# A change to a kernel

A Trainium2 kernel in raw Bass. Each change is traced through the code before it is run; then its result is given, and at the end why.

## The inputs

The reference program's inputs, by name, type and shape:

~~~text
x: float32 [64, 64, 1024]
cond_128: float32 [64, 128]
fside_S_0: float32 [64]
L0_cond_weight: float32 [64, 16, 9]
L0_cond_c_weight: float32 [64, 128]
L0_ffn_kernel: float32 [1024, 1024]
L0_ffn_bias: float32 [1024]
~~~

## The kernel

This version passes the check below.

~~~python
from contextlib import ExitStack
import concourse.bass as bass
from concourse import mybir
ALU = mybir.AluOpType
ACT = mybir.ActivationFunctionType
F32 = mybir.dt.float32
F32R = mybir.dt.float32r
BF16 = mybir.dt.bfloat16
I16 = mybir.dt.int16
AX_X = mybir.AxisListType.X
P = 128
N, C, L = 64, 64, 1024
GROUPS, TAPS, C_DIM = 4, 9, 128
CG = C // GROUPS
Q = P // CG
BLOCKS = L // Q
WIN = BLOCKS + 1
PAD = TAPS // 2
NS = P // CG
TILES = N // NS * GROUPS
F = 1024
HALF = 512
NH = HALF // BLOCKS
JH = HALF // P
TINY = 2.0 ** -126
LAG = (2, 4)
TAIL = LAG[1] + 1
XWIN, XSPLIT, LEVELS, YRING, ORING, RSRING = 4, 3, 6, 5, 5, 8
KB = F // P
K_INT = 4
ACT_K = (1, 3)
DVE_K = (0, 2, 4, 5, 6, 7)
WARM = 2
LAST = TILES - 1
def build(nc, xw, xr, wt, cond_t, cw_t, cond_bias, ker, bias, out):
    with ExitStack() as ctx:
        def sb(name, shape, dt):
            return ctx.enter_context(nc.sbuf_tensor(name, shape, dt))
        def ps(name, shape, dt=F32):
            return ctx.enter_context(nc.psum_tensor(name, shape, dt))
        def sem(name):
            return ctx.enter_context(nc.semaphore(name))
        ident = sb("ident", [P, P], F32)
        ident_b = sb("ident_b", [P, P], BF16)
        ones = sb("ones", [P, P], F32)
        mask = sb("mask", [P, NS], F32)
        same = sb("same", [P, CG], F32)
        same_b = sb("same_b", [P, Q, CG], F32)
        warm = sb("warm", [P, 2], F32)
        select = sb("select", [P, N], F32R)
        w_raw = sb("w_raw", [P, 2, Q, GROUPS, CG], F32)
        w_hi = sb("w_hi", [P, 2, GROUPS, Q, CG], F32R)
        w_lo = sb("w_lo", [P, 2, GROUPS, Q, CG], F32R)
        condt = sb("condt", [C_DIM, N], F32)
        cond2 = sb("cond2", [C_DIM, 2, N], F32)
        cwt = sb("cwt", [C_DIM, C], F32)
        cbias = sb("cbias", [1, C], F32)
        ctx_r = sb("ctx_r", [P, C], F32R)
        ctx2 = sb("ctx2", [P, GROUPS, Q, CG], F32R)
        k_raw = sb("k_raw", [P, KB, Q * P], F32)
        k_max = sb("k_max", [P, KB], F32)
        k_scale = sb("k_scale", [P, KB], F32)
        k_inv = sb("k_inv", [P, KB], F32)
        k_int = sb("k_int", [P, K_INT, Q * P], I16)
        k_scale_b = sb("k_scale_b", [P, F], F32)
        kq = sb("kq", [P, Q, F], BF16)
        b_row = sb("b_row", [P, F], F32)
        b_stat = sb("b_stat", [P, 4], F32)
        b_int = sb("b_int", [P, F], I16)
        bq = sb("bq", [P, F], F32)
        xwin = sb("xwin", [P, XWIN, NS * WIN], F32)
        x_hi = sb("x_hi", [P, XSPLIT, NS, WIN], F32R)
        x_lo = sb("x_lo", [P, XSPLIT, NS, WIN], F32R)
        col_max = sb("col_max", [P, 2, NS, Q], F32)
        scale8 = sb("scale8", [P, 2, NS], F32)
        inv8 = sb("inv8", [P, 2, NS], F32)
        picked = sb("picked", [P, 2, NS], F32)
        row_scale = sb("row_scale", [P, RSRING], F32)
        a_int = sb("a_int", [P, 2, NS * BLOCKS], I16)
        a_t = sb("a_t", [P, LEVELS, Q, NS, CG], BF16)
        y = sb("y", [P, YRING, F], F32)
        y_max = sb("y_max", [P, 2], F32)
        y_scale = sb("y_scale", [P, 2], F32)
        y_inv = sb("y_inv", [P, 2], F32)
        y_int = sb("y_int", [P, 2, F], I16)
        o_sb = sb("o_sb", [P, ORING, F], F32)
        conv_ps = ps("conv_ps", [P, 2, 2, HALF])
        dense_ps = ps("dense_ps", [P, 2, HALF])
        small_ps = ps("small_ps", [P, HALF])
        spread_ps = small_ps[:, 0:NS * Q]
        cmax_ps = small_ps[:, NS * Q:NS * Q + NS]
        rmax_ps = small_ps[:, NS * Q + NS:NS * Q + 2 * NS]
        turn_ps = ps("turn_ps", [P, NS, P], I16)
        s = {name: sem(name) for name in (
            "cond_in", "b_in", "ones_made", "ident_made", "ident_b_made", "warm_made",
            "mask_made", "same_made", "same_b_made", "select_made", "cond_made", "ctx_mm",
            "ctx_rounded", "ctx_made", "w_hi_made", "w_lo_made",
            "k_max_made", "k_scale_made", "k_inv_made", "k_rounded_dve", "k_rounded_act",
            "k_turned", "k_taken", "b_max_made", "b_scale_made", "b_inv_made",
            "b_rounded", "b_made",
            "hi_made", "lo_made", "conv_made", "col_max_made", "col_max_masked",
            "max_spread", "row_max_made", "scale_made", "picked_made", "inv_made", "a_rounded", "a_rounded_dve", "a_turned",
            "a_made", "dense_made0", "dense_made1", "scaled0", "scaled1", "biased0", "biased1",
            "y_max_made", "y_scale_made", "y_inv_made", "y_rounded", "y_dequantised", "o_made", "last_rounded", "last_made")}
        w_in = [sem(f"w_in{i}") for i in range(2)]
        xwin_in = [sem(f"xwin_in{i}") for i in range(XWIN)]
        k_in = [sem(f"k_in{i}") for i in range(KB // 2)]
        x_in = [sem(f"x_in{i}") for i in range(ORING)]
        stored = [sem(f"stored{i}") for i in range(ORING)]
        def conv_cols(at):
            return conv_ps[:, at].rearrange("p h (n b) -> p (h n) b", b=BLOCKS)
        block = ctx.enter_context(nc.Block())
        def wait(eng, name, value):
            if value > 0:
                eng.wait_ge(s[name] if isinstance(name, str) else name, value)
        def there(t):
            return 0 <= t < TILES
        def half(h):
            return slice(h * HALF, (h + 1) * HALF)
        def nth(t, ring):
            return 16 * (t // ring + 1)
        def k_bank(user):
            return dense_ps[:, user % 2 if user < 5 else 1, :]
        K_USERS = (0, 1, 2, 3, "scale0", 4, 5, 6, 7, "scale1")
        def k_taken_of(what):
            return K_USERS.index(what) + 1 if what in K_USERS else 0
        @block.sync
        def _(sp):
            def load_k(pair):
                sp.dma_start(k_raw[:, 2 * pair:2 * pair + 2, :],
                             ker[2 * pair:2 * pair + 2].rearrange("f p d -> p f d")
                             ).then_inc(k_in[pair], 16)
            def load_xwin(t):
                wait(sp, "lo_made", t - XWIN + 1)
                sp.dma_start(xwin[:, t % XWIN, :], xw[t]).then_inc(xwin_in[t % XWIN], 16)
            for ch in range(2):
                sp.dma_start(w_raw[:, ch].rearrange("p q g o -> p (q g o)"), wt[ch]
                             ).then_inc(w_in[ch], 16)
            load_xwin(0)
            load_k(0)
            load_k(1)
            load_xwin(1)
            load_k(2)
            load_k(3)
            load_xwin(2)
            sp.dma_start(b_row[:], bias.partition_broadcast(P)).then_inc(s["b_in"], 16)
            load_xwin(3)
            def load_x(t):
                at = t % ORING
                if t >= ORING:
                    sp.wait_ge(stored[at], nth(t - ORING, ORING))
                sp.dma_start(o_sb[:, at, :], xr[t]).then_inc(x_in[at], 16)
            def store(t):
                sp.wait_ge(s["o_made"], t + 1)
                sp.dma_start(out[t], o_sb[:, t % ORING, :]).then_inc(stored[t % ORING], 16)
            def store_last():
                for h in range(2):
                    sp.wait_ge(s["last_made"], h + 1)
                    sp.dma_start(out[LAST][:, half(h)], o_sb[:, LAST % ORING, half(h)]
                                 ).then_inc(stored[LAST % ORING], 16)
            for k in range(1, TILES + TAIL + 1):
                if XWIN <= k + XWIN - 1 < TILES:
                    load_xwin(k + XWIN - 1)
                if there(k - TAIL + 2):
                    load_x(k - TAIL + 2)
                if 0 <= k - TAIL - 1 < LAST:
                    store(k - TAIL - 1)
            store_last()
            for at in range(ORING):
                sp.wait_ge(stored[at], nth(LAST - (LAST - at) % ORING, ORING)
                           + 16 * (at == LAST % ORING))
        @block.gpsimd
        def _(pool):
            pool.memset(ones[:], 1.0).then_inc(s["ones_made"], 1)
            pool.wait_ge(s["ones_made"], 1)
            pool.affine_select(out=ident[:], in_=ones[:], compare_op=ALU.is_equal, fill=0.0,
                               base=0, pattern=[[-1, P]], channel_multiplier=1
                               ).then_inc(s["ident_made"], 1)
            def split_w(ch):
                pool.wait_ge(s["w_hi_made"], ch + 1)
                pool.tensor_tensor(w_lo[:, ch], w_raw[:, ch].rearrange("p q g o -> p g q o"),
                                   w_hi[:, ch].bitcast(F32), ALU.subtract
                                   ).then_inc(s["w_lo_made"], 1)
            def split(t):
                wait(pool, "hi_made", t + 1)
                wait(pool, "conv_made", t - XSPLIT + 1)
                at = t % XSPLIT
                pool.tensor_tensor(x_lo[:, at].rearrange("p n b -> p (n b)"),
                                   xwin[:, t % XWIN, :],
                                   x_hi[:, at].bitcast(F32).rearrange("p n b -> p (n b)"),
                                   ALU.subtract).then_inc(s["lo_made"], 1)
            def add_x(t):
                at = t % ORING
                wait(pool, "y_dequantised", t + 1)
                pool.wait_ge(x_in[at], nth(t, ORING))
                pool.tensor_tensor(o_sb[:, at, :], y[:, t % YRING, :], o_sb[:, at, :], ALU.add
                                   ).then_inc(s["o_made"], 1)
            for ch in range(2):
                split_w(ch)
            for t in range(2):
                split(t)
            for k in range(TILES + TAIL):
                if there(k + 2):
                    split(k + 2)
                if 0 <= k - TAIL < LAST:
                    add_x(k - TAIL)
        @block.scalar
        def _(act):
            act.dma_start(condt[:], cond_t).then_inc(s["cond_in"], 16)
            act.dma_start(cwt[:], cw_t).then_inc(s["cond_in"], 16)
            act.dma_start(cbias[:], cond_bias.unsqueeze(0)).then_inc(s["cond_in"], 16)
            act.wait_ge(s["ones_made"], 1)
            act.activation(warm[:], ones[:, 0:2], ACT.Copy, scale=ones[:, 2:3]
                           ).then_inc(s["warm_made"], 1)
            act.wait_ge(s["ident_made"], 1)
            act.copy(ident_b[:], ident[:]).then_inc(s["ident_b_made"], 1)
            for part in range(2):
                rows = slice(part * N, (part + 1) * N)
                act.copy(select[rows, :], ident[rows, rows]).then_inc(s["select_made"], 1)
            act.wait_ge(s["cond_in"], 48)
            act.copy(cond2[:], condt[:].unsqueeze(1).to_broadcast([C_DIM, 2, N])
                     ).then_inc(s["cond_made"], 1)
            for ch in range(2):
                act.wait_ge(w_in[ch], 16)
                act.copy(w_hi[:, ch], w_raw[:, ch].rearrange("p q g o -> p g q o")
                         ).then_inc(s["w_hi_made"], 1)
            def round_x(t):
                wait(act, xwin_in[t % XWIN], nth(t, XWIN))
                wait(act, "conv_made", t - XSPLIT + 1)
                wait(act, "lo_made", t - XSPLIT + 1)
                act.copy(x_hi[:, t % XSPLIT].rearrange("p n b -> p (n b)"),
                         xwin[:, t % XWIN, :]).then_inc(s["hi_made"], 1)
            def k_round(fb):
                act.wait_ge(s["k_inv_made"], fb // 2 + 1)
                act.activation(k_int[:, fb % K_INT], k_raw[:, fb, :], ACT.Copy,
                               scale=k_inv[:, fb:fb + 1]).then_inc(s["k_rounded_act"], 1)
            def k_take(user):
                act.wait_ge(s["k_turned"], user + 1)
                what = K_USERS[user]
                if what in ("scale0", "scale1"):
                    ins = act.copy(k_scale_b[:, half(int(what[-1]))], k_bank(user))
                else:
                    ins = act.copy(kq[:, :, what * P:(what + 1) * P],
                                   k_bank(user).bitcast(I16).rearrange("b (q f) -> b q f", q=Q))
                ins.then_inc(s["k_taken"], 1)
            def bias_levels():
                act.wait_ge(s["b_inv_made"], 1)
                act.activation(b_int[:], b_row[:], ACT.Copy, scale=b_stat[:, 2:3]
                               ).then_inc(s["b_rounded"], 1)
                act.wait_ge(s["b_rounded"], 1)
                act.activation(bq[:], b_int[:], ACT.Copy, scale=b_stat[:, 1:2]
                               ).then_inc(s["b_made"], 1)
            def take_levels(t):
                wait(act, "a_turned", t + 1)
                wait(act, "dense_made0", t - LEVELS + 1)
                wait(act, "dense_made1", t - LEVELS + 1)
                act.copy(a_t[:, t % LEVELS].rearrange("b q j o -> b j q o"),
                         turn_ps[:].rearrange("b j (q o) -> b j q o", q=Q)
                         ).then_inc(s["a_made"], 1)
            def round_levels(t):
                at = t % 2
                wait(act, "inv_made", t + 1)
                wait(act, "a_turned", t - 1)
                for n in range(NS // 2, NS):
                    ins = act.activation(a_int[:, at, n * BLOCKS:(n + 1) * BLOCKS],
                                         conv_cols(at)[:, n, :], ACT.Copy,
                                         scale=inv8[:, at, n:n + 1])
                ins.then_inc(s["a_rounded"], 1)
            def quantise(t):
                wait(act, "y_inv_made", t + 1)
                wait(act, "y_dequantised", t - 1)
                act.activation(y_int[:, t % 2], y[:, t % YRING, :], ACT.Copy,
                               scale=y_inv[:, t % 2:t % 2 + 1]).then_inc(s["y_rounded"], 1)
                wait(act, "y_rounded", t + 1)
                act.activation(y[:, t % YRING, :], y_int[:, t % 2], ACT.Copy,
                               scale=y_scale[:, t % 2:t % 2 + 1]).then_inc(s["y_dequantised"], 1)
            def quantise_last():
                at = LAST % 2
                wait(act, "y_inv_made", LAST + 1)
                wait(act, "y_dequantised", LAST - 1)
                for h in range(2):
                    act.activation(y_int[:, at, half(h)], y[:, LAST % YRING, half(h)], ACT.Copy,
                                   scale=y_inv[:, at:at + 1]).then_inc(s["last_rounded"], 1)
            round_x(0)
            k_round(1)
            k_take(0)
            k_take(1)
            round_x(1)
            for k in range(TILES + TAIL - 1):
                if k == 2:
                    take_levels(1)
                    k_take(5)
                    k_take(6)
                    round_x(4)
                    bias_levels()
                elif k == 3:
                    k_take(7)
                    k_take(8)
                    take_levels(2)
                    round_x(5)
                else:
                    if k == 4:
                        k_take(9)
                    if there(k - 1):
                        take_levels(k - 1)
                    if there(k + 2):
                        round_x(k + 2)
                if k == 0:
                    k_round(3)
                    k_take(2)
                    k_take(3)
                    k_take(4)
                if there(k - TAIL):
                    quantise(k - TAIL)
                if there(k):
                    round_levels(k)
            quantise_last()
        @block.tensor
        def _(pe):
            def warm_up():
                for i in range(WARM):
                    pe.matmul(dense_ps[:, 1, :].rearrange("p (i f) -> p i f", f=P), ident[:],
                              ident[:].unsqueeze(1).to_broadcast([P, JH, P]),
                              start=True, stop=True)
            pe.wait_ge(s["ident_made"], 1)
            warm_up()
            pe.wait_ge(s["cond_made"], 1)
            pe.matmul(small_ps[:, 0:C], cond2[:].rearrange("d p n -> d (p n)"), cwt[:],
                      start=True, stop=False)
            pe.matmul(small_ps[:, 0:C], ones[0:1, :], cbias[:], start=False, stop=True
                      ).then_inc(s["ctx_mm"], 1)
            warm_up()
            def conv(t):
                at, g, n0 = t % 2, t % GROUPS, t // GROUPS * NS
                x_at = t % XSPLIT
                wait(pe, "a_rounded_dve", t - 1)
                wait(pe, "a_rounded", t - 1)
                wait(pe, "hi_made", t + 1)
                for hs in range(2):
                    ns = slice(n0 + hs * NH, n0 + (hs + 1) * NH)
                    mm = pe.matmul(
                        conv_ps[:, at, hs, :].rearrange("p (n b) -> p n b", n=NH),
                        ctx2[:, g].rearrange("k q o -> k (q o)"),
                        select[:, ns].unsqueeze(2).to_broadcast([P, NH, BLOCKS]),
                        start=True, stop=False, skip_group_check=True)
                for x, w in ((x_hi, w_hi), (x_hi, w_lo), (x_lo, w_hi)):
                    if x is x_lo:
                        wait(pe, "lo_made", t + 1)
                    for ch in range(2):
                        for hs in range(2):
                            mm = pe.matmul(
                                conv_ps[:, at, hs, :].rearrange("p (n b) -> p n b", n=NH),
                                w[:, ch, g].rearrange("p q o -> p (q o)"),
                                x[:, x_at, hs * NH:(hs + 1) * NH, ch:ch + BLOCKS],
                                start=False, stop=False, skip_group_check=True)
                mm.then_inc(s["conv_made"], 1)
            def spread_max(t):
                wait(pe, "col_max_masked", t + 1)
                if t == 0:
                    pe.wait_ge(s["same_b_made"], 1)
                pe.matmul(spread_ps, same_b[:].rearrange("p q o -> p (q o)"),
                          col_max[:, t % 2].rearrange("p n q -> p (n q)"),
                          start=True, stop=True).then_inc(s["max_spread"], 1)
            def turn_levels(t):
                wait(pe, "a_rounded_dve", t + 1)
                wait(pe, "a_rounded", t + 1)
                wait(pe, "a_made", t)
                for j in range(NS):
                    mm = pe.transpose(turn_ps[:, j, :].bitcast(BF16),
                                      a_int[:, t % 2, j * BLOCKS:(j + 1) * BLOCKS].bitcast(BF16),
                                      ident_b[:])
                mm.then_inc(s["a_turned"], 1)
            def dense(t, h):
                wait(pe, "a_made", t + 1)
                wait(pe, f"biased{h}", t)
                if t == 0:
                    pe.wait_ge(s["k_taken"], k_taken_of(f"scale{h}"))
                for q in range(Q):
                    mm = pe.matmul(dense_ps[:, h, :],
                                   a_t[:, t % LEVELS, q].rearrange("b j o -> b (j o)"),
                                   kq[:, q, half(h)], start=(q == 0), stop=(q == Q - 1))
                mm.then_inc(s[f"dense_made{h}"], 1)
            def k_turn(user):
                wait(pe, "k_taken", user if user > 5 else user - 1)
                what = K_USERS[user]
                if what in ("scale0", "scale1"):
                    h = int(what[-1])
                    pe.wait_ge(s["k_inv_made"], 2 * (h + 1))
                    for j in range(JH):
                        f = h * JH + j
                        mm = pe.matmul(k_bank(user)[:, j * P:(j + 1) * P],
                                       k_scale[:, f:f + 1].to_broadcast([P, P]), ident[:],
                                       start=True, stop=True)
                else:
                    if what in ACT_K:
                        pe.wait_ge(s["k_rounded_act"], ACT_K.index(what) + 1)
                    else:
                        pe.wait_ge(s["k_rounded_dve"], DVE_K.index(what) + 1)
                    for q in range(Q):
                        mm = pe.transpose(
                            k_bank(user).bitcast(BF16)[:, q * P:(q + 1) * P],
                            k_int[:, what % K_INT, q * P:(q + 1) * P].bitcast(BF16), ident_b[:])
                mm.then_inc(s["k_turned"], 1)
            pe.wait_ge(s["ident_b_made"], 1)
            pe.wait_ge(s["w_lo_made"], 2)
            pe.wait_ge(s["select_made"], 2)
            pe.wait_ge(s["ctx_made"], 2)
            def k_turns(first, last):
                for user in range(first, last + 1):
                    k_turn(user)
            for k in range(TILES + LAG[1]):
                if k == 4:
                    k_turn(9)
                if there(k):
                    conv(k)
                if k == 0:
                    k_turns(0, 1)
                if k == 1:
                    k_turns(2, 4)
                if k == 3:
                    k_turns(7, 8)
                if k in (2, 3, TILES):
                    dense(k - LAG[0], 0)
                    if k == TILES:
                        dense(k - LAG[1], 1)
                    turn_levels(k - 1)
                    if k == 2:
                        k_turns(5, 6)
                    if there(k):
                        spread_max(k)
                elif k == 1:
                    spread_max(k)
                    turn_levels(k - 1)
                else:
                    if there(k - 1):
                        turn_levels(k - 1)
                    if there(k - LAG[0]):
                        dense(k - LAG[0], 0)
                    if there(k):
                        spread_max(k)
                    if there(k - LAG[1]):
                        dense(k - LAG[1], 1)
        @block.vector
        def _(dve):
            dve.wait_ge(s["ident_made"], 1)
            dve.tensor_reduce(mask[:], ident[:].rearrange("p (q o) -> p q o", q=Q), AX_X, ALU.add
                              ).then_inc(s["mask_made"], 1)
            dve.tensor_reduce(same[:], ident[:].rearrange("p (q o) -> p o q", q=Q), AX_X, ALU.add
                              ).then_inc(s["same_made"], 1)
            dve.wait_ge(s["same_made"], 1)
            dve.tensor_copy(same_b[:], same[:].unsqueeze(1).to_broadcast([P, Q, CG])
                            ).then_inc(s["same_b_made"], 1)
            dve.wait_ge(s["ctx_mm"], 1)
            dve.tensor_copy(ctx_r[:], small_ps[:, 0:C]).then_inc(s["ctx_rounded"], 1)
            dve.wait_ge(s["ctx_rounded"], 1)
            dve.tensor_copy(ctx2[0:N], ctx_r[0:N].bitcast(F32).rearrange("k (g o) -> k g o", g=GROUPS)
                            .unsqueeze(2).to_broadcast([N, GROUPS, Q, CG])
                            ).then_inc(s["ctx_made"], 1)
            dve.tensor_tensor(
                ctx2[N:P],
                small_ps[N:P, 0:C].rearrange("k (g o) -> k g o", g=GROUPS)
                .unsqueeze(2).to_broadcast([N, GROUPS, Q, CG]),
                ctx_r[N:P].bitcast(F32).rearrange("k (g o) -> k g o", g=GROUPS)
                .unsqueeze(2).to_broadcast([N, GROUPS, Q, CG]), ALU.subtract
                ).then_inc(s["ctx_made"], 1)
            def k_levels(pair):
                fs = slice(2 * pair, 2 * pair + 2)
                dve.wait_ge(k_in[pair], 16)
                dve.tensor_reduce(k_max[:, fs], k_raw[:, fs, :], AX_X, ALU.max,
                                  apply_absolute_value=True).then_inc(s["k_max_made"], 1)
                dve.wait_ge(s["k_max_made"], pair + 1)
                dve.tensor_scalar(k_scale[:, fs], k_max[:, fs], 1.0 / 127, TINY, ALU.mult,
                                  ALU.max).then_inc(s["k_scale_made"], 1)
                dve.wait_ge(s["k_scale_made"], pair + 1)
                dve.reciprocal(k_inv[:, fs], k_scale[:, fs]).then_inc(s["k_inv_made"], 1)
                dve.wait_ge(s["k_inv_made"], pair + 1)
                for fb in (2 * pair, 2 * pair + 1):
                    if fb in DVE_K:
                        wait(dve, "k_taken", k_taken_of(fb - K_INT))
                        dve.tensor_scalar(k_int[:, fb % K_INT], k_raw[:, fb, :],
                                          k_inv[:, fb:fb + 1], None, ALU.mult
                                          ).then_inc(s["k_rounded_dve"], 1)
            def bias_scale():
                dve.wait_ge(s["b_in"], 16)
                dve.tensor_reduce(b_stat[:, 0:1], b_row[:], AX_X, ALU.max,
                                  apply_absolute_value=True).then_inc(s["b_max_made"], 1)
                dve.wait_ge(s["b_max_made"], 1)
                dve.tensor_scalar(b_stat[:, 1:2], b_stat[:, 0:1], 1.0 / 32767, TINY, ALU.mult,
                                  ALU.max).then_inc(s["b_scale_made"], 1)
                dve.wait_ge(s["b_scale_made"], 1)
                dve.reciprocal(b_stat[:, 2:3], b_stat[:, 1:2]).then_inc(s["b_inv_made"], 1)
            def scale_half(t, h):
                wait(dve, f"dense_made{h}", t + 1)
                dve.scalar_tensor_tensor(out=dense_ps[:, h, :], in0=dense_ps[:, h, :],
                                         scalar=row_scale[:, t % RSRING:t % RSRING + 1],
                                         in1=k_scale_b[:, half(h)],
                                         op0=ALU.mult, op1=ALU.mult).then_inc(s[f"scaled{h}"], 1)
            def add_bias(t, h):
                wait(dve, f"scaled{h}", t + 1)
                wait(dve, "b_made", 1)
                wait(dve, "o_made", t - YRING + 1)
                dve.tensor_tensor(y[:, t % YRING, half(h)], dense_ps[:, h, :], bq[:, half(h)],
                                  ALU.add).then_inc(s[f"biased{h}"], 1)
            def column_max(t):
                wait(dve, "conv_made", t + 1)
                dve.tensor_reduce(cmax_ps,
                                  conv_ps[:, t % 2].rearrange("p h (n b) -> p (h n) b", b=BLOCKS),
                                  AX_X, ALU.max, apply_absolute_value=True
                                  ).then_inc(s["col_max_made"], 1)
                wait(dve, "col_max_made", t + 1)
                wait(dve, "max_spread", t - 1)
                if t == 0:
                    dve.wait_ge(s["mask_made"], 1)
                dve.tensor_tensor(col_max[:, t % 2], cmax_ps.unsqueeze(2).to_broadcast([P, NS, Q]),
                                  mask[:].unsqueeze(1).to_broadcast([P, NS, Q]), ALU.mult
                                  ).then_inc(s["col_max_masked"], 1)
            def levels(t):
                at, r_at = t % 2, t % RSRING
                wait(dve, "max_spread", t + 1)
                dve.tensor_reduce(rmax_ps, spread_ps.rearrange("p (n q) -> p n q", q=Q),
                                  AX_X, ALU.max).then_inc(s["row_max_made"], 1)
                wait(dve, "row_max_made", t + 1)
                dve.tensor_scalar(scale8[:, at], rmax_ps, 1.0 / 127, TINY, ALU.mult,
                                  ALU.max).then_inc(s["scale_made"], 1)
                wait(dve, "scaled1", t - RSRING + 1)
                dve.tensor_tensor_reduce(out=picked[:, at], in0=rmax_ps, in1=mask[:],
                                         scale=1.0 / 127, scalar=0.0, op0=ALU.mult, op1=ALU.add,
                                         accum_out=row_scale[:, r_at:r_at + 1]
                                         ).then_inc(s["picked_made"], 1)
                wait(dve, "scale_made", t + 1)
                dve.reciprocal(inv8[:, at], scale8[:, at]).then_inc(s["inv_made"], 1)
                wait(dve, "inv_made", t + 1)
                wait(dve, "a_turned", t - 1)
                half_n = NS // 2
                dve.tensor_tensor(a_int[:, at, 0:HALF].rearrange("p (n b) -> p n b", b=BLOCKS),
                                  conv_cols(at)[:, 0:half_n, :],
                                  inv8[:, at, 0:half_n].unsqueeze(2)
                                  .to_broadcast([P, half_n, BLOCKS]), ALU.mult
                                  ).then_inc(s["a_rounded_dve"], 1)
            def out_scale(t):
                at = slice(t % 2, t % 2 + 1)
                wait(dve, "biased0", t + 1)
                wait(dve, "biased1", t + 1)
                dve.tensor_reduce(y_max[:, at], y[:, t % YRING, :], AX_X, ALU.max,
                                  apply_absolute_value=True).then_inc(s["y_max_made"], 1)
                wait(dve, "y_max_made", t + 1)
                wait(dve, "y_dequantised", t - 1)
                dve.tensor_scalar(y_scale[:, at], y_max[:, at], 1.0 / 127, TINY, ALU.mult,
                                  ALU.max).then_inc(s["y_scale_made"], 1)
                wait(dve, "y_scale_made", t + 1)
                dve.reciprocal(y_inv[:, at], y_scale[:, at]).then_inc(s["y_inv_made"], 1)
            def add_x_last():
                at, o_at = LAST % 2, LAST % ORING
                dve.wait_ge(x_in[o_at], nth(LAST, ORING))
                for h in range(2):
                    dve.wait_ge(s["last_rounded"], h + 1)
                    dve.scalar_tensor_tensor(out=o_sb[:, o_at, half(h)], in0=y_int[:, at, half(h)],
                                             scalar=y_scale[:, at:at + 1],
                                             in1=o_sb[:, o_at, half(h)],
                                             op0=ALU.mult, op1=ALU.add
                                             ).then_inc(s["last_made"], 1)
            k_levels(0)
            for k in range(TILES + TAIL):
                if there(k):
                    column_max(k)
                if k < 3:
                    k_levels(1 + k)
                if there(k - TAIL):
                    out_scale(k - TAIL)
                if there(k - LAG[0]):
                    scale_half(k - LAG[0], 0)
                if there(k):
                    levels(k)
                if k == 1:
                    bias_scale()
                if there(k - LAG[0]):
                    add_bias(k - LAG[0], 0)
                if there(k - LAG[1]):
                    scale_half(k - LAG[1], 1)
                    add_bias(k - LAG[1], 1)
            add_x_last()
def kernel(x, cond_128, fside_S_0, L0_cond_weight, L0_cond_c_weight, L0_ffn_kernel, L0_ffn_bias):
    import numpy as np
    import concourse.bacc as bacc
    from concourse.bass_utils import run_bass_kernel_spmd
    x = np.asarray(x).reshape(N // NS, NS, GROUPS, CG, L)
    padded = np.pad(x, ((0, 0),) * 4 + ((PAD, PAD),))
    windows = padded.reshape(N // NS, NS, GROUPS, CG, WIN, Q)[..., ::-1].transpose(0, 2, 5, 3, 1, 4)
    taps = np.asarray(L0_cond_weight).reshape(GROUPS, CG, CG, TAPS)[..., ::-1].transpose(2, 3, 0, 1)
    taps = np.pad(taps.reshape(CG, TAPS, C), ((0, 0), (Q - 1, Q - 1), (0, 0)))
    toeplitz = np.stack([np.stack([taps[:, Q * (1 - ch) + u:Q * (1 - ch) + u + Q]
                                   for u in range(Q)]) for ch in range(2)])
    turned = np.asarray(L0_ffn_kernel).reshape(P, Q, KB, P).transpose(2, 3, 1, 0)
    arrays = {
        "x_windows": windows.reshape(TILES, P, NS * WIN),
        "x_rows": x.transpose(0, 2, 1, 3, 4).reshape(TILES, P, L),
        "taps": toeplitz.reshape(2, P, Q * C),
        "cond_t": np.asarray(cond_128).T,
        "c_weight_t": np.asarray(L0_cond_c_weight).T,
        "cond_bias": np.asarray(fside_S_0),
        "ffn_kernel": turned.reshape(KB, P, Q * P),
        "ffn_bias": np.asarray(L0_ffn_bias),
    }
    arrays = {k: np.ascontiguousarray(v) for k, v in arrays.items()}
    nc = bacc.Bacc("TRN2", target_bir_lowering=False, num_devices=1)
    args = [nc.dram_tensor(k, v.shape, mybir.dt.from_np(v.dtype), kind="ExternalInput").ap()
            for k, v in arrays.items()]
    out = nc.dram_tensor("out", (TILES, P, F), F32, kind="ExternalOutput").ap()
    build(nc, *args, out)
    got = run_bass_kernel_spmd(nc, [arrays], core_ids=[0]).results[0]["out"]
    return np.ascontiguousarray(got.reshape(N // NS, GROUPS, NS, CG, F).transpose(0, 2, 1, 3, 4)
                                ).reshape(N, C, F)
~~~

## The check

Each version is built for the chip and then run in the instruction-level simulator with its race detector on. The run must end, and the outputs must be finite and agree with the reference within bounds. A version can fail by a data race, a semaphore race, a deadlock, NaN or inf, wrong values, a read of memory that it has not written, or a refusal by the build. The simulator fills memory that was never written with NaN and refuses most reads of bytes that still belong to an earlier tile.

## Change 1, to the kernel above

~~~diff
--- before.py
+++ after.py
@@ -31,6 +31,7 @@
 ACT_K = (1, 3)
 DVE_K = (0, 2, 4, 5, 6, 7)
 WARM = 2
+DVE_N = 2
 LAST = TILES - 1
 def build(nc, xw, xr, wt, cond_t, cw_t, cond_bias, ker, bias, out):
     with ExitStack() as ctx:
@@ -77,6 +78,7 @@
         picked = sb("picked", [P, 2, NS], F32)
         row_scale = sb("row_scale", [P, RSRING], F32)
         a_int = sb("a_int", [P, 2, NS * BLOCKS], I16)
+        a_turn = sb("a_turn", [P, 2, NS, P], I16)
         a_t = sb("a_t", [P, LEVELS, Q, NS, CG], BF16)
         y = sb("y", [P, YRING, F], F32)
         y_max = sb("y_max", [P, 2], F32)
@@ -90,7 +92,6 @@
         spread_ps = small_ps[:, 0:NS * Q]
         cmax_ps = small_ps[:, NS * Q:NS * Q + NS]
         rmax_ps = small_ps[:, NS * Q + NS:NS * Q + 2 * NS]
-        turn_ps = ps("turn_ps", [P, NS, P], I16)
         s = {name: sem(name) for name in (
             "cond_in", "b_in", "ones_made", "ident_made", "ident_b_made", "warm_made",
             "mask_made", "same_made", "same_b_made", "select_made", "cond_made", "ctx_mm",
@@ -99,12 +100,13 @@
             "k_turned", "k_taken", "b_max_made", "b_scale_made", "b_inv_made",
             "b_rounded", "b_made",
             "hi_made", "lo_made", "conv_made", "col_max_made", "col_max_masked",
-            "max_spread", "row_max_made", "scale_made", "picked_made", "inv_made", "a_rounded", "a_rounded_dve", "a_turned",
+            "max_spread", "row_max_made", "scale_made", "picked_made", "inv_made", "a_rounded", "a_rounded_dve",
             "a_made", "dense_made0", "dense_made1", "scaled0", "scaled1", "biased0", "biased1",
             "y_max_made", "y_scale_made", "y_inv_made", "y_rounded", "y_dequantised", "o_made", "last_rounded", "last_made")}
         w_in = [sem(f"w_in{i}") for i in range(2)]
         xwin_in = [sem(f"xwin_in{i}") for i in range(XWIN)]
         k_in = [sem(f"k_in{i}") for i in range(KB // 2)]
+        turned = [sem(f"turned{i}") for i in range(2)]
         x_in = [sem(f"x_in{i}") for i in range(ORING)]
         stored = [sem(f"stored{i}") for i in range(ORING)]
         def conv_cols(at):
@@ -145,6 +147,13 @@
             load_xwin(2)
             sp.dma_start(b_row[:], bias.partition_broadcast(P)).then_inc(s["b_in"], 16)
             load_xwin(3)
+            def turn_levels(t):
+                at = t % 2
+                sp.wait_ge(s["a_rounded_dve"], t + 1)
+                sp.wait_ge(s["a_rounded"], t + 1)
+                wait(sp, "a_made", t - 1)
+                sp.dma_start_transpose(out=a_turn[:, at], in_=a_int[:, at, :]
+                                       ).then_inc(turned[at], 16)
             def load_x(t):
                 at = t % ORING
                 if t >= ORING:
@@ -163,6 +172,8 @@
                     load_xwin(k + XWIN - 1)
                 if there(k - TAIL + 2):
                     load_x(k - TAIL + 2)
+                if there(k - 1):
+                    turn_levels(k - 1)
                 if 0 <= k - TAIL - 1 < LAST:
                     store(k - TAIL - 1)
             store_last()
@@ -251,17 +262,18 @@
                 act.activation(bq[:], b_int[:], ACT.Copy, scale=b_stat[:, 1:2]
                                ).then_inc(s["b_made"], 1)
             def take_levels(t):
-                wait(act, "a_turned", t + 1)
+                act.wait_ge(turned[t % 2], nth(t, 2))
                 wait(act, "dense_made0", t - LEVELS + 1)
                 wait(act, "dense_made1", t - LEVELS + 1)
                 act.copy(a_t[:, t % LEVELS].rearrange("b q j o -> b j q o"),
-                         turn_ps[:].rearrange("b j (q o) -> b j q o", q=Q)
+                         a_turn[:, t % 2].rearrange("b j (q o) -> b j q o", q=Q)
                          ).then_inc(s["a_made"], 1)
             def round_levels(t):
                 at = t % 2
                 wait(act, "inv_made", t + 1)
-                wait(act, "a_turned", t - 1)
-                for n in range(NS // 2, NS):
+                if t > 1:
+                    act.wait_ge(turned[at], nth(t - 2, 2))
+                for n in range(DVE_N, NS):
                     ins = act.activation(a_int[:, at, n * BLOCKS:(n + 1) * BLOCKS],
                                          conv_cols(at)[:, n, :], ACT.Copy,
                                          scale=inv8[:, at, n:n + 1])
@@ -361,15 +373,6 @@
                 pe.matmul(spread_ps, same_b[:].rearrange("p q o -> p (q o)"),
                           col_max[:, t % 2].rearrange("p n q -> p (n q)"),
                           start=True, stop=True).then_inc(s["max_spread"], 1)
-            def turn_levels(t):
-                wait(pe, "a_rounded_dve", t + 1)
-                wait(pe, "a_rounded", t + 1)
-                wait(pe, "a_made", t)
-                for j in range(NS):
-                    mm = pe.transpose(turn_ps[:, j, :].bitcast(BF16),
-                                      a_int[:, t % 2, j * BLOCKS:(j + 1) * BLOCKS].bitcast(BF16),
-                                      ident_b[:])
-                mm.then_inc(s["a_turned"], 1)
             def dense(t, h):
                 wait(pe, "a_made", t + 1)
                 wait(pe, f"biased{h}", t)
@@ -419,27 +422,14 @@
                     k_turns(2, 4)
                 if k == 3:
                     k_turns(7, 8)
-                if k in (2, 3, TILES):
+                if there(k - LAG[0]):
                     dense(k - LAG[0], 0)
-                    if k == TILES:
-                        dense(k - LAG[1], 1)
-                    turn_levels(k - 1)
-                    if k == 2:
-                        k_turns(5, 6)
-                    if there(k):
-                        spread_max(k)
-                elif k == 1:
+                if k == 2:
+                    k_turns(5, 6)
+                if there(k):
                     spread_max(k)
-                    turn_levels(k - 1)
-                else:
-                    if there(k - 1):
-                        turn_levels(k - 1)
-                    if there(k - LAG[0]):
-                        dense(k - LAG[0], 0)
-                    if there(k):
-                        spread_max(k)
-                    if there(k - LAG[1]):
-                        dense(k - LAG[1], 1)
+                if there(k - LAG[1]):
+                    dense(k - LAG[1], 1)
         @block.vector
         def _(dve):
             dve.wait_ge(s["ident_made"], 1)
@@ -530,9 +520,10 @@
                 wait(dve, "scale_made", t + 1)
                 dve.reciprocal(inv8[:, at], scale8[:, at]).then_inc(s["inv_made"], 1)
                 wait(dve, "inv_made", t + 1)
-                wait(dve, "a_turned", t - 1)
-                half_n = NS // 2
-                dve.tensor_tensor(a_int[:, at, 0:HALF].rearrange("p (n b) -> p n b", b=BLOCKS),
+                if t > 1:
+                    dve.wait_ge(turned[at], nth(t - 2, 2))
+                half_n = DVE_N
+                dve.tensor_tensor(a_int[:, at, 0:half_n * BLOCKS].rearrange("p (n b) -> p n b", b=BLOCKS),
                                   conv_cols(at)[:, 0:half_n, :],
                                   inv8[:, at, 0:half_n].unsqueeze(2)
                                   .to_broadcast([P, half_n, BLOCKS]), ALU.mult
~~~

### Trace

1. The diff in order.
 - Constant `DVE_N = 2`.
 - New SBUF `a_turn` [P, 2, NS, P] int16; PSUM `turn_ps` removed.
 - Semaphore `a_turned` removed; `turned[0..1]` added.
 - SP: new `turn_levels(t)`, a transposing DMA from `a_int[:, at, :]` to `a_turn[:, at]`, called for k-1 between `load_x` and `store`.
 - ACT: `take_levels` waits on `turned` and reads `a_turn`; `round_levels` waits on `turned` and covers n in 2..7.
 - PE: `turn_levels` removed and the tail of its loop merged.
 - DVE: `levels` waits on `turned`; its multiply covers n in 0..1.

2. Constants. CG = 16, Q = 8, BLOCKS = 128, NS = 8, NH = 4, JH = 4, TILES = 8*4 = 32, LAST = 31. `a_turn` adds 2*8*128*2 = 4096 bytes per partition. The large SBUF items are k_raw 32768, y 20480, o_sb 20480, xwin 16512, kq 16384, x_hi and x_lo 12384 each, a_t 12288, three w buffers 12288, k_int 8192. With the rest the total is about 197392 bytes, against roughly 212992 usable. Space is not the problem, and PSUM shrinks by one bank.

3. Is the transposing DMA legal? It is issued from SP, its type is 2-byte int16, it has 128 partitions, and it writes SBUF. The Trainium skill's page on DMA allows a plain transpose only from SP or ACT, for 2-byte elements, into SBUF with partitions a multiple of 16 and 32-byte alignment. Each slot is 2048 bytes, so alignment can hold. Input [128, 1024] turned in 128-column blocks gives [b, j, p], the layout the old PE transposes gave. All transposes come from SP, one stream. The printed lines do not contain the builder's shape check.

4. Who orders the transposed data? SP waits `a_rounded_dve >= t+1` and `a_rounded >= t+1`, so both halves of `a_int[:, at]` are written. It waits `a_made >= t-1`, so `take_levels(t-2)` has read the same `a_turn` slot. For t = 0 and 1 that wait is skipped and the slots are fresh. `take_levels(t)` waits `turned[t % 2] >= nth(t, 2)`: t = 0 gives 16, t = 2 gives 32, t = 31 gives 256. Data is complete at each full count.

5. Can two DMAs in flight share one `turned` semaphore? The transpose of t waits for `a_made >= t-1`, which follows ACT's wait for transpose t-2 on the same semaphore. DVE's and ACT's waits for `nth(t-2, 2)` also precede the rounds that transpose t needs. So no increment of t can meet a wait meant for t-2.

6. Is `a_int` reused safely? At t = 2 both writers wait `turned[0] >= 16`; at t = 31 both wait `turned[1] >= 16*15 = 240`, transpose 29. The DMA has read the slot by then.

7. Does the new SP order deadlock? At SP k = 1: `load_xwin(4)` needs `lo_made >= 1`, done by pool before its loop; then the transpose of 0 needs rounds of 0, which need conv(0), spread_max(0) and levels(0). ACT k = 0 first takes users 2 to 4, which PE turns at k = 1 after conv(1); conv(1) skips its round wait. So round_levels(0) is reached. A middle trip, SP k = 10: the transpose of 9 needs ACT's round_levels(9), after take_levels(8), whose DMA went out at SP k = 9. store(4) needs quantise(4) at ACT k = 9 and add_x(4) at pool k = 9; both reachable. At k = 32 the transpose of 31 goes out and take_levels(31) at ACT k = 32 meets it. No cycle.

8. The PE loop. k = 2: conv(2), dense(0,0), k_turns(5,6), spread_max(2). dense(0,0) needs `a_made >= 1` from ACT k = 1, and `k_taken >= 5`. User 6 waits `k_taken >= 6`, given by ACT k = 2 after take_levels(1), which needs only tile 1's rounds. k = 4: k_turn(9), conv(4), dense(2,0), spread_max(4), dense(0,1) with `k_taken >= 10`. k = 32: dense(30,0), dense(28,1); k = 33: dense(31,0), dense(29,1); k = 35: dense(31,1). Every dense is issued once.

9. Waits removed with the PE block: PE no longer waits for `a_rounded_dve >= k` ahead of spread_max(k). Could spread_max overwrite `spread_ps` while levels(k-1) reads it? It waits `col_max_masked >= k+1`, an increment DVE makes after levels(k-1) in its strict FIFO. The `conv_ps` reuse keeps its own waits for t-2 on both rounding semaphores. `row_scale` still reaches scale_half through `a_rounded_dve`, SP, `turned`, `a_made` and `dense_made0`.

10. What does the moved split do in PSUM? `conv_ps` is [P, 2, 2, HALF] fp32, so each `conv_ps[:, at, h]` is 512*4 = 2048 bytes, one bank. `conv_cols(at)` makes n = h*4 + n', so n 0..3 lie in bank h = 0 and n 4..7 in bank h = 1. Before, DVE read n 0..3 and ACT n 4..7: different banks. Now DVE reads n 0, 1 in bank h = 0, and ACT starts with `range(DVE_N, NS)`, n = 2 and 3, also bank h = 0, on the same 128 partitions.

11. Does anything order those two reads? DVE issues its multiply after `inv_made >= t+1` and `turned[at]`; ACT issues n = 2 after exactly the same two. Neither waits for the other's `a_rounded` semaphore. At t = 0 both start once `inv_made` reaches 1, unless ACT is still busy taking k users; at a middle tile such as t = 10 both are normally released together. The Trainium skill's page on PSUM says any two engines on one bank and quadrant collide, ScalarE read with VectorE read included, even at disjoint columns. No line closes this.

12. Weighing. The DMA transpose, its ring, the loops and the space close. The unordered DVE and ACT reads of the same `conv_ps` bank remain on every tile. A conflict over a PSUM bank is the expected first failure. The remaining doubt is whether the detector reports a pair of reads, and the unseen shape rule of the transpose builder.

Verdict before the run: it fails with a data race (chance of passing: 27 in 100).

### Result

The version failed with a data race.

~~~text
PsumBankConflict: PSUM bank conflict (core 0): Activation READ(conv_ps) and the earlier DVE READ(conv_ps) both use PSUM bank 0, partitions 0-31, and nothing orders them: the earlier instruction is DVE instruction #22 and engine Activation is only synchronized with DVE instructions through #21.
Prior Instruction I-2686 : DVE TensorTensor wait:S[inv_made]>=1 out=[dt.int16@a_int_set:[[2048, 128], [1, 256]]] in=[dt.float32@conv_ps_set:[[2048, 128], [1, 256]], dt.float32@inv8_set:[[16, 128], [1, 2], [0, 128]]] op=AluOpType.mult  update:S[a_rounded_dve]++1
Current Instruction I-608 : ACT Activation wait:S[inv_made]>=1 out=[dt.int16@a_int_set+256:[[2048, 128], [1, 128]]] in=[dt.float32@conv_ps_set+256:[[2048, 128], [1, 128]], 0, dt.float32@inv8_set+2:[[16, 128], [1, 1]], 0] func=ActivationFunctionType.Copy 
~~~

## Trying a fix

Step 11 found this fault. The message's ACT read at conv_ps+256 is n = 2 of tile 0, against DVE instruction #22 on n = 0 and 1 in bank 0; ACT knew DVE only through #21, `inv_made`. ACT has to wait for `a_rounded_dve`.

~~~diff
--- before.py
+++ after.py
@@ -274,4 +274,5 @@
                 if t > 1:
                     act.wait_ge(turned[at], nth(t - 2, 2))
+                wait(act, "a_rounded_dve", t + 1)
                 for n in range(DVE_N, NS):
                     ins = act.activation(a_int[:, at, n * BLOCKS:(n + 1) * BLOCKS],
~~~

The new wait puts every ACT read of tile t after DVE's multiply of tile t, and `conv` already waits for both before the bank is rewritten. DVE's multiply needs `inv_made` and transpose t-2, neither later than this ACT wait, so no cycle arises. No space is added. The doubt left is what the first fault hid: the transposing DMA's block layout, which only the output values can confirm. Chance of passing: 77 in 100.

The patched version passed the check.

The pass confirms that the order suffices and that the transpose's block layout gives right values; the patched version was not run on a chip. It cures the fault but orders more than needed: n = 4 to 7 lie in the other bank, yet also wait for DVE's multiply, so their overlap with it is given up. Doing those four first and waiting only before n = 2 was another place in `round_levels`.

## Why change 1 failed

Two engines on one PSUM bank and quadrant need an order, even for two reads at disjoint columns. The Trainium skill's page on PSUM measured ScalarE and VectorE reads colliding on trn2, with an error and mostly wrong data, so on a chip the values read would be at risk whenever the reads overlap; this kernel was not run there. Before the change, the split at `NS // 2` fell on the bank boundary.

The trace in hindsight. The forecast before the first run was right, by the real cause: steps 10 and 11 decided it.

One side claim is off. Step 9: the old PE did not always wait "for `a_rounded_dve >= k` ahead of spread_max(k)"; at k = 1 it called `spread_max(k)` first.

The failure settles one doubt of step 12: the detector reports a pair of reads. The build also accepted the transpose, whose shape check step 3 left open as unprinted, and the patched version's pass bears out its layout.

To carry over. When a change moves a work split between two engines over a PSUM tensor, recompute which 2 KiB bank each side touches, and require an order between the engines, by a wait or a chain of waits, wherever they share a bank and quadrant, even if both only read disjoint columns.
